# A change to a kernel

A Trainium2 kernel in raw Bass. Each change is traced through the code before it is run; then its result is given, and at the end why.

## The inputs

From the reference program:

~~~python
kernel_name = 'mk_gnn_resnorm_d2_gnn_r8_1b3ecb'
~~~

The reference program's inputs, by name, type and shape:

~~~text
x: float32 [6250, 256]
src: int32 [200000]
dst: int32 [200000]
edge_weight: float32 [200000]
node_vec: float32 [6250]
L0_gnn_gat_w: float32 [256, 256]
L0_gnn_gat_a_src: float32 [4, 64]
L0_gnn_gat_a_tgt: float32 [4, 64]
L0_gnn_gat_b: float32 [256]
L0_gnn_ln_local_g: float32 [256]
L0_gnn_ln_local_b: float32 [256]
L0_gnn_ln_global_g: float32 [256]
L0_gnn_ln_global_b: float32 [256]
L0_gnn_ln2_g: float32 [256]
L0_gnn_ln2_b: float32 [256]
L0_gnn_in_proj_w: float32 [512, 256]
L0_gnn_conv_w: float32 [256, 4]
L0_gnn_conv_b: float32 [256]
L0_gnn_x_proj_w: float32 [48, 256]
L0_gnn_dt_proj_w: float32 [256, 16]
L0_gnn_dt_proj_b: float32 [256]
L0_gnn_A_log: float32 [256, 16]
L0_gnn_D_param: float32 [256]
L0_gnn_out_proj_w: float32 [256, 256]
L0_gnn_wl: float32 [256, 256]
L0_gnn_wg: float32 [256, 256]
L0_gnn_ff1_w: float32 [512, 256]
L0_gnn_ff1_b: float32 [512]
L0_gnn_ff2_w: float32 [256, 512]
L0_gnn_ff2_b: float32 [256]
L1_gnn_W: float32 [256, 256]
L1_gnn_b: float32 [256]
L1_gnn_gamma: float32 [256]
L1_gnn_beta: float32 [256]
~~~

## The kernel

This version passes the check below. Parts that the changes do not touch are left out, as marked.

~~~python
from contextlib import ExitStack
import concourse.bass as bass
from concourse import mybir
F32 = mybir.dt.float32
BF16 = mybir.dt.bfloat16
I32 = mybir.dt.int32
ALU = mybir.AluOpType
ACT = mybir.ActivationFunctionType
AX = mybir.AxisListType
N, E, D = 6250, 200000, 256
HEADS, HD = 4, 64
TP = 125
TILES = N // TP
KB = 8
EDGES_SB = KB * TP
NSB = E // EDGES_SB
W = 48
NA = N + W + 6
ROW = D + HEADS
DSTATE, DCONV, DTR = 16, 4, 16
CH = 500
CT = CH // TP
NCH = -(-N // CH)
NP = NCH * CH
HI, LO = 98, 64
NHIST = HI * LO
SPLITS = 3
EPS = 1e-5
NEG = -3.0e38
class Link:
    def __init__(self, eng, sem):
        self.eng, self.sem, self.n = eng, sem, 0
# ... lines 33 to 36 left out
    def restart(self):
        self.eng.sem_clear(self.sem)
        self.n = 0
# ... lines 40 to 42 left out
    def sb(self, name, shape, dt=F32):
        return self.stack.enter_context(self.nc.sbuf_tensor(self.prefix + name, shape, dt))
    def ps(self, name, shape, dt=F32):
        return self.stack.enter_context(self.nc.psum_tensor(self.prefix + name, shape, dt))
    def sem(self, name):
        self.sems.append(self.nc.alloc_semaphore(self.prefix + name))
        return self.sems[-1]
# ... lines 50 to 52 left out
def rsqrt(v, link, out, value, half, square):
    MAGIC, STEPS = float(0x5F3759DF), 3
    link(v.tensor_scalar(out.bitcast(I32), value.bitcast(I32), 1, None, ALU.logical_shift_right))
    v.tensor_scalar(half, value, -0.5, None, ALU.mult)
    link(v.tensor_scalar(out.bitcast(I32), out.bitcast(I32), -1.0, MAGIC, ALU.mult, ALU.add))
    for _ in range(STEPS):
        link(v.tensor_tensor(square, out, out, ALU.mult))
        link(v.tensor_tensor(square, square, half, ALU.mult))
        link(v.scalar_tensor_tensor(out, square, 1.5, out, ALU.add, ALU.mult))
def tables_block(nc, A, S, K):
    G = 5
    GN = G * TP
    HC = 16
    HSTEPS = E // TP // HC
    with ExitStack() as stack:
        M = Parts(nc, stack, "tab_")
# ... lines 69 to 95 left out
        const_in, weights_in, dst_in, src_in = (M.sem(n) for n in ("const_in", "weights_in", "dst_in", "src_in"))
# ... lines 97 to 104 left out
        link_v, pad_ready, pad_out = M.sem("link_v"), M.sem("pad_ready"), M.sem("pad_out")
# ... lines 106 to 121 left out
                def step(i, last):
                    for par in range(2):
                        sp.wait_ge(proj_copied, i * (2 * G) + (par + 1) * G)
                        sp.dma_start(rows_dram[bass.ds(i * 2 + par, 1)].rearrange("a p j c -> (a p) j c"),
                                     rows[:, par, :, 0:ROW]).then_inc(rows_out[par], 16)
                        sp.wait_ge(rows_maxed, i * 2 + par + 1)
                        sp.dma_start(scores_dram[bass.ds(i * 2 + par, 1)].rearrange("a p j c -> (a p) j c"),
                                     split[:, par].rearrange("p j s h -> p j (s h)")).then_inc(scores_out[par], 16)
                        if not last:
                            sp.dma_start(xt[:, par], xT[:, :, bass.ds((i * 2 + par + 2) * GN, GN)]).then_inc(xt_in[par], 16)
# ... lines 132 to 163 left out
                def step(i, first):
                    for par in range(2):
                        pe.wait_ge(xt_in[par], (i + 1) * 16)
                        for j in range(G):
                            if not (first and par == 0):
                                pe.wait_ge(proj_copied, i * (2 * G) + (par - 1) * G + j + 1)
                            for k in range(2):
                                last = nc.tensor.matmul(psr[j][:, :], xt[:, par, k, j * TP:(j + 1) * TP], waug[:, k],
                                                        start=(k == 0), stop=(k == 1))
                            last.then_inc(proj_done, 1)
# ... lines 174 to 194 left out
                def step(i, first):
                    for par in range(2):
                        if not first:
                            act.wait_ge(rows_out[par], i * 16)
                            act.wait_ge(scores_out[par], i * 16)
                            act.wait_ge(rows_maxed, i * 2 + par - 1)
                        for j in range(G):
                            act.wait_ge(proj_done, i * (2 * G) + par * G + j + 1)
                            act.copy(rows[:, par, j], psr[j][:, :]).then_inc(proj_copied, 1)
# ... lines 204 to 261 left out
def ranks_block(nc, A, S, K):
    PADT = (NP - N) // TP
    with ExitStack() as stack:
        M = Parts(nc, stack, "rank_")
# ... lines 266 to 268 left out
        x_in, z_ready, z_out, rank_ready, scattered, link_v = (
            M.sem(n) for n in ("x_in", "z_ready", "z_out", "rank_ready", "scattered", "link_v"))
# ... lines 271 to 292 left out
def mamba_block(nc, A, S, K):
    ODD = [1.0 / 13, 1.0 / 11, 1.0 / 9, 1.0 / 7, 1.0 / 5, 1.0 / 3]
    with ExitStack() as stack:
        M = Parts(nc, stack, "mam_")
# ... lines 297 to 319 left out
        pos = M.sb("pos", [128, 2, CH])
# ... lines 321 to 335 left out
        params_in, x_in, x_turned, xT_ready = (M.sem(n) for n in ("params_in", "x_in", "x_turned", "xT_ready"))
# ... lines 337 to 342 left out
        y_ready, out_done, out_copied, stored = (M.sem(n) for n in ("y_ready", "out_done", "out_copied", "stored"))
        a_ready, history, init_ready, link_v, link_a = (M.sem(n) for n in ("a_ready", "history", "init_ready", "link_v", "link_a"))
        with nc.Block() as block:
            @block.sync
            def _(sp):
# ... lines 348 to 353 left out
                ys = S.ys.rearrange("(c j p) f -> c p j f", j=CT, p=TP)
                sp.dma_start(xr[:, :, :], xs[0]).then_inc(x_in, 16)
                def step(c, last):
                    if not last:
                        sp.wait_ge(x_turned, c + 1)
                        sp.dma_start(xr[:, :, :], xs[bass.ds(c + 1, 1)].rearrange("a p j f -> (a p) j f")).then_inc(x_in, 16)
                    sp.wait_ge(out_copied, (c + 1) * CT)
                    sp.dma_start(ys[bass.ds(c, 1)].rearrange("a p j f -> (a p) j f"), yrows[:, :, :]).then_inc(stored, 16)
# ... lines 362 to 534 left out
def edge_pass(nc, A, S, K, weighted):
# ... lines 536 to 543 left out
    with ExitStack() as stack:
        M = Parts(nc, stack, "gat_" if weighted else "gcn_")
# ... lines 546 to 554 left out
        psT = [M.ps(f"psT{i}", [128, 512]) for i in range(2)]
        if weighted:
# ... lines 557 to 568 left out
            emax = M.sb("emax", [TP, KB, HEADS])
# ... lines 570 to 589 left out
        link_v, ticks, credited = M.sem("link_v"), M.sem("ticks"), M.sem("credited")
        key_parts_in, key_ready, key_out, keys_in, col_done, col_copied = (
            M.sem(n) for n in ("key_parts_in", "key_ready", "key_out", "keys_in", "col_done", "col_copied"))
        rows_used = weighed if weighted else summed
        def in_rounds(eng, before, step, after):
            turns = eng.value_load(K.rounds[0:1, 0:1], min_val=1, max_val=-(-N // W))
# ... lines 596 to 607 left out
        def hold(eng, sem, value):
            eng.wait_ge(sem, value)
            eng.sem_inc(ticks, 1)
        with nc.Block() as block:
            @block.sync
            def _(sp):
                if weighted:
                    sp.dma_start(degrow[:, :], S.deg[0:N].rearrange("(t p) -> t p", p=TP)).then_inc(key_parts_in, 16)
                    sp.dma_start(noise[:, :], A.node_vec.rearrange("(t p) -> t p", p=TP)).then_inc(key_parts_in, 16)
                    sp.dma_start(tri[:, :], A.tri).then_inc(key_parts_in, 16)
# ... lines 618 to 625 left out
                def step(m, q, u):
                    s = q * 4 + u
                    n = m * 4 + u
                    hold(sp, summed, DONE(n - 4))
                    sp.dma_start(src[:, u], A.src_cols[bass.ds(s, 1)].rearrange("a p k -> (a p) k")).then_inc(src_in[u], 16)
                    sp.dma_start(dst[:, u], A.dst_cols[bass.ds(s, 1)].rearrange("a p k -> (a p) k")).then_inc(dst_in[u], 16)
                    if weighted:
                        hold(sp, b_done, DONE(n - 2))
                        at = sp.value_load(base_i[0:1, bass.ds(s, 1)], min_val=0, max_val=N)
                        sp.dma_start(dstrow[:, u % 2], A.dst[bass.ds(s * EDGES_SB, EDGES_SB)].partition_broadcast(W)
                                     ).then_inc(dstrow_in[u % 2], 16)
                        sp.dma_start(tscore[:, u % 2], S.stgt[bass.ds(at, W), :]).then_inc(tscore_in[u % 2], 16)
                in_rounds(sp, before, step, nothing)
                if weighted:
                    sp.wait_ge(emax_ready, 1)
                    sp.dma_start(S.emax.rearrange("(p a) -> p a", a=1), emax1[:, :]).then_inc(emax_out, 16)
                    sp.wait_ge(emax_out, 16)
                    sp.dma_start(emaxall[:, :], S.emax.partition_broadcast(TP)).then_inc(emax_in, 16)
            @block.gpsimd
            def _(pool):
                pool.wait_ge(credited, 1)
                def step(m, q, u):
                    s = q * 4 + u
                    hold(pool, src_in[u], (m + 1) * 16)
                    hold(pool, rows_used, DONE(m * 4 + u - 4))
                    for k in range(KB):
                        pool.indirect_dma_start(rows[:, u, k, :], None, table,
                                                bass.IndirectOffsetOnAxis(ap=src[:, u, k:k + 1], axis=0)).then_inc(rows_in[u], 16)
                in_rounds(pool, nothing, step, nothing)
            @block.tensor
            def _(pe):
                if weighted:
                    pe.wait_ge(key_ready, 1)
                    nc.tensor.transpose(psT[0][0:TP, 0:TILES], keyrow[:, :],
                                        K.ident[0:TILES, 0:TILES]).then_inc(col_done, 1)
# ... lines 661 to 699 left out
            def _(act):
                if weighted:
                    act.wait_ge(col_done, 1)
                    act.copy(keycol[:, :], psT[0][0:TP, 0:TILES]).then_inc(col_copied, 1)
                act.wait_ge(credited, 1)
                def copy_sums(n, u):
                    act.wait_ge(summed, DONE(n))
                    act.wait_ge(turned, DONE(n - 2))
                    act.copy(part[:, u % 2], psA[u % 2][:, 0:cols]).then_inc(copied, 1)
                def step(m, q, u):
                    n = m * 4 + u
                    if weighted:
                        act.wait_ge(scored, DONE(n))
                        act.wait_ge(summed, DONE(n - 2))
                        act.activation(wrows[:, u % 2, :, D:ROW], expo[:, u % 2], ACT.Exp).then_inc(w_ready, 1)
                    if not (isinstance(q, int) and q == 0 and u == 0):
                        copy_sums(n - 1, (u - 1) % 4)
# ... lines 717 to 720 left out
            def _(v):
# ... lines 722 to 767 left out
                def scores(m, s, u):
# ... lines 769 to 779 left out
                    v.tensor_tensor(expo[:, u % 2], score[:, :, :], bound[:, :, :], ALU.subtract).then_inc(scored, 1)
                    link(v.tensor_tensor(masked[:, :, :], score[:, :, :], outside[:, u].unsqueeze(2).to_broadcast([TP, KB, HEADS]), ALU.add))
                    link(v.tensor_tensor(emax[:, :, :], emax[:, :, :], masked[:, :, :], ALU.max))
                def window(s):
                    return v.value_load(base_i[0:1, bass.ds(s, 1)], min_val=0, max_val=N)
                def add_sums(m, u, at):
                    n = m * 4 + u
                    hold(v, turned, DONE(n))
                    there = K.sums[:, :, bass.ds(at, W)]
                    if weighted:
                        v.tensor_tensor(K.den[:, bass.ds(at, W)], K.den[:, bass.ds(at, W)], psT[u % 2][0:HEADS + 1, 2 * W:3 * W], ALU.add)
                    v.tensor_tensor(there, there, psT[u % 2][:, 0:2 * W].rearrange("p (k w) -> p k w", k=2), ALU.add).then_inc(added, 1)
                    hold(v, added, DONE(n))
                def weigh(m, s, u):
                    v.wait_ge(w_ready, DONE(m * 4 + u))
                    v.tensor_tensor(wrows[:, u % 2, :, 0:D].rearrange("p k (h f) -> p k h f", h=HEADS),
                                    rows[:, u, :, 0:D].rearrange("p k (h f) -> p k h f", h=HEADS),
                                    wrows[:, u % 2, :, D:ROW].unsqueeze(3).to_broadcast([TP, KB, HEADS, HD]), ALU.mult).then_inc(weighed, 1)
                def before(r):
                    link.restart()
                    select(r * QUADS, 0, 0)
                    select(r * QUADS, 1, 1)
                    if weighted:
                        hold(v, keys_in, (r + 1) * 16)
                def step(m, q, u):
                    s = q * 4 + u
                    known = isinstance(s, int)
                    if u == 0:
                        link.restart()
                    if weighted:
                        scores(m, s, u)
                    if not (known and s >= NSB - 2):
                        select(m + (u + 2) // 4, s + 2, (u + 2) % 4)
                    if weighted:
                        weigh(m, s, u)
                    at = None if known and s == 0 else window(s - 1)
                    if weighted:
                        rank_piece(q, u)
                    if at is not None:
                        add_sums(m - (1 if u == 0 else 0), (u - 1) % 4, at)
                    if known and s == NSB - 1:
                        add_sums(m, u, window(s))
                def after(r):
                    link.restart()
                    link(v.tensor_scalar(base[:, :], base[:, :], float(W), float(N), ALU.add, ALU.min))
                    v.tensor_copy(base_i[:, :], base[0:1, :]).then_inc(base_ready, 1)
                in_rounds(v, before, step, after)
                if weighted:
                    link.restart()
                    v.tensor_reduce(emax1[:, :], emax[:, :, :], axis=AX.XY, op=ALU.max).then_inc(emax_ready, 1)
                    v.wait_ge(emax_in, 16)
                    link(v.tensor_reduce(K.emax[:, :], emaxall[:, :], axis=AX.X, op=ALU.max))
        M.close()
def nodes_block(nc, A, S, K):
# ... lines 834 to 839 stand in the diff
        ff1 = M.sb("ff1", [128, 2, 2 * D])
# ... lines 841 to 867 stand in the diff
        var, rstd, half, square = (M.sb(n, [TP, G]) for n in ("var", "rstd", "half", "square"))
        psR = M.ps("psR", [TP, G, 512])
        psT = M.ps("psT", [128, 2, 512])
# ... lines 871 to 892 stand in the diff
                for t, a in ((wgate[:, 0:2], A.wlT), (wgate[:, 2:4], A.wgT), (ff1[:, :, :], A.ff1_wT), (ff2[:, :, :], A.ff2_wT)):
# ... lines 894 to 997 stand in the diff
                v.wait_ge(weights_in, 96)
                def vec(n):
                    return vecs[:, n].unsqueeze(1).to_broadcast([TP, G, D])
                def layer_norm(out, t, gain=None, shift=None, signal=None):
                    for j in range(G):
                        last = v.bn_stats(stats[:, j], t[:, j])
                    link(last)
                    for j in range(G):
                        last = v.bn_aggr(mv[:, j], stats[:, j])
                    link(last)
                    link(v.tensor_scalar(var[:, :], mv[:, :, 1], EPS, None, ALU.add))
                    rsqrt(v, link, rstd[:, :], var[:, :], half[:, :], square[:, :])
                    for j in range(G):
# ... lines 1011 to 1063 stand in the diff
    CHUNKS = N // CN
    with ExitStack() as stack:
        M = Parts(nc, stack, "out_")
        w = M.sb("w", [128, 2, D])
        vec = M.sb("vec", [128, 3, 2])
        dinv = M.sb("dinv", [128, N])
        g = M.sb("g", [128, 2, CN])
        o = M.sb("o", [128, 2, N])
        stats = M.sb("stats", [128, 2, CHUNKS, 6])
        mv = M.sb("mv", [128, 2, 2])
        gain = M.sb("gain", [128, 2])
        shift = M.sb("shift", [128, 2])
        act_o = M.sb("act_o", [128, 2, CN])
        x1 = M.sb("x1", [TP, 2, D])
        res = M.sb("res", [TP, 2, D])
        stat1 = M.sb("stat1", [TP, 2, 6])
        mv1 = M.sb("mv1", [TP, 2, 2])
        y = M.sb("y", [TP, 2, D])
        var, half, square = (M.sb(n, [128, 2]) for n in ("var", "half", "square"))
        rstd = M.sb("rstd", [TP, 2])
        psO = M.ps("psO", [128, 2, 512])
        psT = M.ps("psT", [TP, 2, 512])
        weights_in, dinv_in, g_ready, o_done, scaled, o_ready = (M.sem(n) for n in ("weights_in", "dinv_in", "g_ready", "o_done", "scaled", "o_ready"))
        norm_ready, relu_ready, turned, x1_in, y_ready, stored = (M.sem(n) for n in ("norm_ready", "relu_ready", "turned", "x1_in", "y_ready", "stored"))
        stat_ready, link_v, link_a, ticks = (M.sem(n) for n in ("stat_ready", "link_v", "link_a", "ticks"))
        def hold(eng, sem, value):
            eng.wait_ge(sem, value)
            eng.sem_inc(ticks, 1)
        def chunks(eng, step):
            step(0, True)
            with eng.Fori(1, CHUNKS) as c:
                step(c, False)
        def by_chunk(dram, c):
            return dram.rearrange("(g j p) c -> g p j c", j=2, p=TP)[bass.ds(c, 1)].rearrange("a p j c -> (a p) j c")
        with nc.Block() as block:
            @block.sync
            def _(sp):
                sp.dma_start(w[:, :, :], A.gcn_w.rearrange("(k p) n -> p k n", p=128)).then_inc(weights_in, 16)
                sp.dma_start(vec[:, :, :], A.colvecs).then_inc(weights_in, 16)
                sp.dma_start(dinv[:, :], S.dinv.partition_broadcast(128)).then_inc(dinv_in, 16)
                def step(c, first):
                    if not first:
                        hold(sp, y_ready, c)
                    sp.dma_start(x1[:, :, :], by_chunk(S.x1, c)).then_inc(x1_in, 16)
                    hold(sp, y_ready, c + 1)
                    sp.dma_start(by_chunk(out, c), y[:, :, :]).then_inc(stored, 16)
                chunks(sp, step)
                sp.wait_ge(stored, 16 * CHUNKS)
            @block.tensor
            def _(pe):
                pe.wait_ge(weights_in, 32)
                def product(c, first):
                    if not first:
# ... lines 1117 to 1122 left out
                def turn(c, first):
                    hold(pe, relu_ready, c + 1)
                    if not first:
                        hold(pe, y_ready, c)
                    for j in range(2):
                        for k in range(2):
                            last = nc.tensor.transpose(psT[:, j, k * 128:(k + 1) * 128], act_o[:, k, j * TP:(j + 1) * TP], K.ident[:, :])
                    last.then_inc(turned, 1)
# ... lines 1131 to 1133 left out
            def _(act):
                def bias(c, first):
# ... lines 1136 to 1139 left out
                def relu(c, first):
# ... lines 1141 to 1144 left out
                    last.then_inc(relu_ready, 1)
                act.wait_ge(weights_in, 32)
# ... lines 1147 to 1150 left out
            def _(v):
                link = Link(v, link_v)
                v.wait_ge(dinv_in, 16)
                def scale(c, first):
                    v.wait_ge(o_done, c + 1)
                    v.tensor_tensor(o[:, :, bass.ds(c * CN, CN)], psO[:, :, 0:CN],
                                    dinv[:, bass.ds(c * CN, CN)].unsqueeze(1).to_broadcast([128, 2, CN]), ALU.mult).then_inc(scaled, 1)
# ... lines 1158 to 1170 left out
                v.tensor_tensor(shift[:, :], vec[:, 2], shift[:, :], ALU.subtract).then_inc(norm_ready, 1)
                link.restart()
                def last_norm(c, first):
# ... lines 1174 to 1185 left out
                    if not first:
                        v.wait_ge(stored, c * 16)
# ... lines 1188 to 1192 left out
def build(nc, A, out):
    S, K = Named(), Named()
    S.proj = nc.dram_tensor("proj_rows", (N, ROW), F32).ap()
    S.stgt = nc.dram_tensor("target_scores", (NA, SPLITS * HEADS), BF16).ap()
    S.smax = nc.dram_tensor("source_maxima", (TP * HEADS,), F32).ap()
    S.low = nc.dram_tensor("window_lows", (NSB,), F32).ap()
    S.span = nc.dram_tensor("superblock_widths", (NSB,), F32).ap()
    S.deg = nc.dram_tensor("out_degrees", (NHIST,), F32).ap()
    S.key = nc.dram_tensor("keys", (N,), F32).ap()
    S.rank = nc.dram_tensor("ranks", (N,), I32).ap()
    S.xs = nc.dram_tensor("ordered_rows", (NP, D), F32).ap()
    S.ys = nc.dram_tensor("mamba_rows", (NP, D), F32).ap()
    S.x1 = nc.dram_tensor("x1_rows", (N, D), F32).ap()
    S.x1d = nc.dram_tensor("x1_scaled_rows", (N, D), F32).ap()
    S.dinv = nc.dram_tensor("degree_scales", (N,), F32).ap()
    S.emax = nc.dram_tensor("score_maxima", (TP,), F32).ap()
    with ExitStack() as stack:
        P = Parts(nc, stack, "")
        K.ident = P.sb("ident", [128, 128])
        K.iota = P.sb("iota", [128, 128])
        K.pidx = P.sb("pidx", [128, 1])
        K.steps = P.sb("steps", [1, 132])
        K.low = P.sb("low", [128, NSB])
        K.smax = P.sb("smax", [TP, HEADS])
        K.rounds = P.sb("rounds", [1, 1], I32)
        K.rank = P.sb("rank", [TP, TILES], I32)
        K.smaller = P.sb("smaller", [TP, 4 * TILES])
        K.ties = P.sb("ties", [TP, TILES])
        K.sums = P.sb("sums", [128, 2, NA])
        K.den = P.sb("den", [HEADS + 1, NA])
        K.emax = P.sb("emax", [TP, 1])
# ... lines 1224 to 1232 left out
def layout(inputs):
# ... lines 1234 to 1241 left out
    halves = lambda a: np.ascontiguousarray(a.reshape(2, 128, -1).transpose(1, 0, 2))
# ... lines 1243 to 1273 left out
~~~

## The check

Each version is built for the chip and then run in the instruction-level simulator with its race detector on. The run must end, and the outputs must be finite and agree with the reference within bounds. A version can fail by a data race, a semaphore race, a deadlock, NaN or inf, wrong values, a read of memory that it has not written, or a refusal by the build. The simulator fills memory that was never written with NaN and refuses most reads of bytes that still belong to an earlier tile. The race detector takes semaphore waits and drains, with what follows from them, as order. Queue order serves between TensorE's matmuls and transposes, except in the row-tile case below; on another engine it does not order a compute instruction's write after an earlier compute instruction's read, whatever the distance. It also counts as data races, when nothing orders them, two engines on one PSUM bank and 32-partition quadrant, reads included; two matmuls from different row tiles of one tiling mode into one bank and quadrant; and two Pool instructions in which different Q7 cores both read or both write the same 16 partitions, the cores being counted from each operand's start partition. A wait on an engine's compute instruction covers its earlier compute instructions. Most reads of SBUF or PSUM bytes last written under another tensor's name are refused, padding included.

## Change 1, to the kernel above

~~~diff
--- before.py
+++ after.py
@@ -834,6 +834,9 @@
     G = 2
     GN = G * TP
     GROUPS = N // GN
+    ENTER, MIX, FEED, LEAVE = range(4)
+    TURNS = GROUPS + LEAVE
+    assert TURNS % 4 == 0
     with ExitStack() as stack:
         M = Parts(nc, stack, "node_")
         wgate = M.sb("wgate", [128, 4, D])
@@ -841,27 +844,27 @@
         ff2 = M.sb("ff2", [128, 4, D])
         ff1_b = M.sb("ff1_b", [128, 4])
         vecs = M.sb("vecs", [TP, 8, D])
-        x = M.sb("x", [TP, G, D])
-        ym = M.sb("ym", [TP, G, D])
-        tsc = M.sb("tsc", [TP, G, SPLITS, HEADS], BF16)
-        rank = M.sb("rank", [TP, G], I32)
+        x = M.sb("x", [TP, 4, G, D])
+        ym = M.sb("ym", [TP, 2, G, D])
+        tsc = M.sb("tsc", [TP, 2, G, SPLITS, HEADS], BF16)
+        rank = M.sb("rank", [TP, 2, G], I32)
         sumsT = M.sb("sumsT", [128, 2, GN])
         denT = M.sb("denT", [HEADS + 1, GN])
         eps_e = M.sb("eps_e", [TP, G, HEADS])
         den = M.sb("den", [TP, G, HEADS])
-        count = M.sb("count", [TP, G])
-        dinv = M.sb("dinv", [TP, G])
+        dinv = M.sb("dinv", [TP, 4, G])
         pre = M.sb("pre", [TP, G, D])
         low = M.sb("low", [TP, G, D])
         pos = M.sb("pos", [TP, G, D])
-        hl = M.sb("hl", [TP, G, D])
-        ha = M.sb("ha", [TP, G, D])
+        hl = M.sb("hl", [TP, 2, G, D])
+        ha = M.sb("ha", [TP, 2, G, D])
         gate = M.sb("gate", [TP, G, D])
-        h = M.sb("h", [TP, G, D])
+        h = M.sb("h", [TP, 2, G, D])
         f = M.sb("f", [TP, G, D])
-        x1 = M.sb("x1", [TP, G, D])
-        x1d = M.sb("x1d", [TP, G, D])
-        hT = M.sb("hT", [128, 4, GN])
+        x1 = M.sb("x1", [TP, 2, G, D])
+        x1d = M.sb("x1d", [TP, 2, G, D])
+        gT = M.sb("gT", [128, 4, GN])
+        hT = M.sb("hT", [128, 2, GN])
         rT = M.sb("rT", [128, 4, GN])
         stats = M.sb("stats", [TP, G, 6])
         mv = M.sb("mv", [TP, G, 2])
@@ -871,22 +874,35 @@
         psG = M.ps("psG", [TP, G, 512])
         psF = M.ps("psF", [128, 2, 512])
         GAT_B, LL_G, LL_B, LG_G, LG_B, L2_G, L2_B, FF2_B = range(8)
-        weights_in, x_in, rank_ready, ym_in = (M.sem(n) for n in ("weights_in", "x_in", "rank_ready", "ym_in"))
-        slices_ready, rows_turned, bound_ready, eps_ready = (M.sem(n) for n in ("slices_ready", "rows_turned", "bound_ready", "eps_ready"))
-        pre_ready, elu_ready, normed, hT_done, hT_ready = (M.sem(n) for n in ("pre_ready", "elu_ready", "normed", "hT_done", "hT_ready"))
+        weights_in, rank_ready, stored, dinv_ready = (M.sem(n) for n in ("weights_in", "rank_ready", "stored", "dinv_ready"))
+        x_in = [M.sem(f"x_in{i}") for i in range(4)]
+        tsc_in = [M.sem(f"tsc_in{i}") for i in range(2)]
+        ym_in = [M.sem(f"ym_in{i}") for i in range(2)]
+        slices_ready, rows_turned, bound_ready, eps_ready, rows_used = (
+            M.sem(n) for n in ("slices_ready", "rows_turned", "bound_ready", "eps_ready", "rows_used"))
+        pre_ready, elu_ready, normed, g_turned, g_copied = (M.sem(n) for n in ("pre_ready", "elu_ready", "normed", "g_turned", "g_copied"))
         gate_done, gate_ready, h_ready, h_turned, h_copied = (M.sem(n) for n in ("gate_done", "gate_ready", "h_ready", "h_turned", "h_copied"))
-        ff1_done, relu_ready, ff2_done, x1_ready, x1_turned, x1_copied = (M.sem(n) for n in (
-            "ff1_done", "relu_ready", "ff2_done", "x1_ready", "x1_turned", "x1_copied"))
-        stored, link_v, link_a, ticks, sums_taken = (M.sem(n) for n in ("stored", "link_v", "link_a", "ticks", "sums_taken"))
+        ff1_done, relu_ready, ff2_done, ff2_used, x1_ready, x1_turned, x1_copied = (M.sem(n) for n in (
+            "ff1_done", "relu_ready", "ff2_done", "ff2_used", "x1_ready", "x1_turned", "x1_copied"))
+        link_v, link_a, ticks = (M.sem(n) for n in ("link_v", "link_a", "ticks"))
         def hold(eng, sem, value):
             eng.wait_ge(sem, value)
             eng.sem_inc(ticks, 1)
-        def groups(eng, step):
-            step(0, True)
-            with eng.Fori(1, GROUPS) as g:
-                step(g, False)
-        def by_group(dram):
-            return dram.rearrange("(g j p) c -> g p j c", j=G, p=TP)
+        def turns(eng, turn):
+            def run(i, u):
+                known = isinstance(i, int)
+                turn(i, u, lambda lag: not known or 0 <= i - lag < GROUPS)
+            for u in range(4):
+                run(u, u)
+            with eng.Fori(1, TURNS // 4 - 1) as q:
+                for u in range(4):
+                    run(q * 4 + u, u)
+            for u in range(4):
+                run(TURNS - 4 + u, u)
+        def by_group(dram, g):
+            return dram.rearrange("(g j p) c -> g p j c", j=G, p=TP)[bass.ds(g, 1)].rearrange("a p j c -> (a p) j c")
+        def later(i, n):
+            return not isinstance(i, int) or i >= n
         with nc.Block() as block:
             @block.sync
             def _(sp):
@@ -894,104 +910,150 @@
                     sp.dma_start(t, a.rearrange("(k p) n -> p k n", p=128)).then_inc(weights_in, 16)
                 sp.dma_start(ff1_b[:, :], A.ff1_b).then_inc(weights_in, 16)
                 sp.dma_start(vecs[:, :, :], A.rowvecs.partition_broadcast(TP)).then_inc(weights_in, 16)
-                def step(g, first):
-                    if not first:
-                        hold(sp, x1_ready, g)
-                    sp.dma_start(x[:, :, :], by_group(A.x)[bass.ds(g, 1)].rearrange("a p j c -> (a p) j c")).then_inc(x_in, 16)
-                    sp.dma_start(tsc[:, :, :, :].rearrange("p j s h -> p j (s h)"), by_group(S.stgt[0:N])[bass.ds(g, 1)].rearrange("a p j c -> (a p) j c")).then_inc(x_in, 16)
-                    hold(sp, x1_ready, g + 1)
-                    sp.dma_start(by_group(S.x1)[bass.ds(g, 1)].rearrange("a p j c -> (a p) j c"), x1[:, :, :]).then_inc(stored, 16)
-                    sp.dma_start(by_group(S.x1d)[bass.ds(g, 1)].rearrange("a p j c -> (a p) j c"), x1d[:, :, :]).then_inc(stored, 16)
-                    with nc.allow_non_contiguous_dma(reason="one value a node"):
-                        sp.dma_start(by_group(S.dinv.rearrange("(n c) -> n c", c=1))[bass.ds(g, 1)].rearrange("a p j c -> (a p) j c"),
-                                     dinv[:, :].unsqueeze(2)).then_inc(stored, 16)
-                groups(sp, step)
+                def load(g, u):
+                    sp.dma_start(x[:, u], by_group(A.x, g)).then_inc(x_in[u], 16)
+                    sp.dma_start(tsc[:, u % 2].rearrange("p j s h -> p j (s h)"), by_group(S.stgt[0:N], g)).then_inc(tsc_in[u % 2], 16)
+                load(0, 0)
+                def turn(i, u, on):
+                    if on(ENTER) and not (isinstance(i, int) and i + 1 >= GROUPS):
+                        if later(i, 1):
+                            hold(sp, bound_ready, i)
+                        if later(i, 3):
+                            hold(sp, x1_ready, i - 2)
+                        load(i + 1, (u + 1) % 4)
+                    if on(FEED):
+                        g = i - FEED
+                        hold(sp, x1_ready, g + 1)
+                        sp.dma_start(by_group(S.x1, g), x1[:, u % 2]).then_inc(stored, 16)
+                        sp.dma_start(by_group(S.x1d, g), x1d[:, u % 2]).then_inc(stored, 16)
+                        with nc.allow_non_contiguous_dma(reason="one value a node"):
+                            sp.dma_start(by_group(S.dinv.rearrange("(n c) -> n c", c=1), g),
+                                         dinv[:, (u - FEED) % 4].unsqueeze(2)).then_inc(stored, 16)
+                turns(sp, turn)
                 sp.wait_ge(stored, 48 * GROUPS)
             @block.gpsimd
             def _(pool):
-                def step(g, first):
-                    if not first:
-                        hold(pool, x1_ready, g)
-                    pool.tensor_copy(rank[:, :], K.rank[:, bass.ds(g * G, G)]).then_inc(rank_ready, 1)
-                    hold(pool, rank_ready, g + 1)
-                    for j in range(G):
-                        pool.indirect_dma_start(ym[:, j, :], None, S.ys, bass.IndirectOffsetOnAxis(ap=rank[:, j:j + 1], axis=0)).then_inc(ym_in, 16)
-                groups(pool, step)
+                def turn(i, u, on):
+                    if on(ENTER):
+                        if later(i, 2):
+                            hold(pool, rows_used, i - 1)
+                        pool.tensor_copy(rank[:, u % 2], K.rank[:, bass.ds(i * G, G)]).then_inc(rank_ready, 1)
+                        hold(pool, rank_ready, i + 1)
+                        for j in range(G):
+                            pool.indirect_dma_start(ym[:, u % 2, j, :], None, S.ys,
+                                                    bass.IndirectOffsetOnAxis(ap=rank[:, u % 2, j:j + 1], axis=0)).then_inc(ym_in[u % 2], 16)
+                turns(pool, turn)
             @block.tensor
             def _(pe):
                 pe.wait_ge(weights_in, 96)
-                def step(g, first):
-                    hold(pe, slices_ready, g + 1)
-                    if not first:
-                        pe.wait_ge(x1_copied, g)
-                    for j in range(G):
-                        for half in range(2):
-                            nc.tensor.transpose(psR[:, j, half * 128:(half + 1) * 128], sumsT[:, half, j * TP:(j + 1) * TP], K.ident[:, :])
-                        last = nc.tensor.transpose(psR[:, j, D:D + HEADS + 1], denT[:, j * TP:(j + 1) * TP], K.ident[0:HEADS + 1, 0:HEADS + 1])
-                    last.then_inc(rows_turned, 1)
-                    hold(pe, normed, g + 1)
-                    for j in range(G):
-                        for k in range(4):
-                            row = (hl, ha)[k // 2][:, j, (k % 2) * 128:(k % 2 + 1) * 128]
-                            last = nc.tensor.transpose(psT[:, k // 2, (k % 2) * GN + j * TP:(k % 2) * GN + (j + 1) * TP], row, K.ident[0:TP, 0:TP])
-                    last.then_inc(hT_done, 1)
-                    hold(pe, hT_ready, g + 1)
-                    for j in range(G):
-                        for k in range(4):
-                            last = nc.tensor.matmul(psG[:, j, 0:D], hT[:, k, j * TP:(j + 1) * TP], wgate[:, k], start=(k == 0), stop=(k == 3))
-                    last.then_inc(gate_done, 1)
-                    hold(pe, h_ready, g + 1)
-                    for j in range(G):
-                        for k in range(2):
-                            last = nc.tensor.transpose(psT[:, 0, k * GN + j * TP:k * GN + (j + 1) * TP], h[:, j, k * 128:(k + 1) * 128], K.ident[0:TP, 0:TP])
-                    last.then_inc(h_turned, 1)
-                    hold(pe, h_copied, g + 1)
-                    for m in range(4):
-                        for k in range(2):
-                            last = nc.tensor.matmul(psF[:, m // 2, (m % 2) * GN:(m % 2 + 1) * GN], ff1[:, k, m * 128:(m + 1) * 128], hT[:, k],
-                                                    start=(k == 0), stop=(k == 1))
-                    last.then_inc(ff1_done, 1)
-                    hold(pe, relu_ready, g + 1)
-                    for j in range(G):
-                        for k in range(4):
-                            last = nc.tensor.matmul(psG[:, j, 0:D], rT[:, k, j * TP:(j + 1) * TP], ff2[:, k], start=(k == 0), stop=(k == 3))
-                    last.then_inc(ff2_done, 1)
-                    hold(pe, x1_ready, g + 1)
-                    for j in range(G):
-                        for k in range(2):
-                            last = nc.tensor.transpose(psT[:, 0, k * GN + j * TP:k * GN + (j + 1) * TP], x1d[:, j, k * 128:(k + 1) * 128], K.ident[0:TP, 0:TP])
-                    last.then_inc(x1_turned, 1)
-                groups(pe, step)
+                small = K.ident[0:TP, 0:TP]
+                def turn(i, u, on):
+                    if on(ENTER):
+                        hold(pe, slices_ready, i + 1)
+                        if later(i, 1):
+                            hold(pe, rows_used, i)
+                        for j in range(G):
+                            for k in range(2):
+                                nc.tensor.transpose(psR[:, j, k * 128:(k + 1) * 128], sumsT[:, k, j * TP:(j + 1) * TP], K.ident[:, :])
+                            last = nc.tensor.transpose(psR[:, j, D:D + HEADS + 1], denT[:, j * TP:(j + 1) * TP], K.ident[0:HEADS + 1, 0:HEADS + 1])
+                        last.then_inc(rows_turned, 1)
+                    if on(MIX):
+                        s = (u - MIX) % 2
+                        hold(pe, normed, i - MIX + 1)
+                        if later(i, LEAVE + 1):
+                            hold(pe, x1_copied, i - LEAVE)
+                        for j in range(G):
+                            for k in range(4):
+                                row = (hl, ha)[k // 2][:, s, j, (k % 2) * 128:(k % 2 + 1) * 128]
+                                last = nc.tensor.transpose(psT[:, k // 2, (k % 2) * GN + j * TP:(k % 2) * GN + (j + 1) * TP], row, small)
+                        last.then_inc(g_turned, 1)
+                        hold(pe, g_copied, i - MIX + 1)
+                        if later(i, FEED + 1):
+                            hold(pe, ff2_used, i - FEED)
+                        for j in range(G):
+                            for k in range(4):
+                                last = nc.tensor.matmul(psG[:, j, 0:D], gT[:, k, j * TP:(j + 1) * TP], wgate[:, k], start=(k == 0), stop=(k == 3))
+                        last.then_inc(gate_done, 1)
+                    if on(FEED):
+                        g = i - FEED
+                        s = (u - FEED) % 2
+                        hold(pe, h_ready, g + 1)
+                        for j in range(G):
+                            for k in range(2):
+                                last = nc.tensor.transpose(psT[:, 0, k * GN + j * TP:k * GN + (j + 1) * TP], h[:, s, j, k * 128:(k + 1) * 128], small)
+                        last.then_inc(h_turned, 1)
+                        hold(pe, h_copied, g + 1)
+                        for m in range(4):
+                            for k in range(2):
+                                last = nc.tensor.matmul(psF[:, m // 2, (m % 2) * GN:(m % 2 + 1) * GN], ff1[:, k, m * 128:(m + 1) * 128], hT[:, k],
+                                                        start=(k == 0), stop=(k == 1))
+                        last.then_inc(ff1_done, 1)
+                        hold(pe, relu_ready, g + 1)
+                        if on(MIX):
+                            hold(pe, gate_ready, i - MIX + 1)
+                        for j in range(G):
+                            for k in range(4):
+                                last = nc.tensor.matmul(psG[:, j, 0:D], rT[:, k, j * TP:(j + 1) * TP], ff2[:, k], start=(k == 0), stop=(k == 3))
+                        last.then_inc(ff2_done, 1)
+                    if on(LEAVE):
+                        g = i - LEAVE
+                        s = (u - LEAVE) % 2
+                        hold(pe, x1_ready, g + 1)
+                        if on(FEED):
+                            hold(pe, h_copied, i - FEED + 1)
+                        for j in range(G):
+                            for k in range(2):
+                                last = nc.tensor.transpose(psT[:, 1, k * GN + j * TP:k * GN + (j + 1) * TP], x1d[:, s, j, k * 128:(k + 1) * 128], small)
+                        last.then_inc(x1_turned, 1)
+                turns(pe, turn)
             @block.scalar
             def _(act):
                 link = Link(act, link_a)
                 halves = lambda t: t.rearrange("p (k n) -> p k n", k=2)
                 act.wait_ge(weights_in, 96)
-                def step(g, first):
-                    link.restart()
+                def slices(g, first):
+                    if not first:
+                        hold(act, rows_turned, g)
                     act.copy(sumsT[:, :, :], K.sums[:, :, bass.ds(g * GN, GN)])
                     act.copy(denT[:, :], K.den[:, bass.ds(g * GN, GN)]).then_inc(slices_ready, 1)
-                    act.wait_ge(bound_ready, g + 1)
-                    act.activation(eps_e[:, :, :], den[:, :, :], ACT.Exp, scale=-1.0, bias=K.emax[:, 0:1]).then_inc(eps_ready, 1)
-                    act.wait_ge(pre_ready, g + 1)
-                    act.activation(pos[:, :, :], pre[:, :, :], ACT.Relu)
-                    act.activation(low[:, :, :], low[:, :, :], ACT.Exp).then_inc(elu_ready, 1)
-                    act.wait_ge(hT_done, g + 1)
-                    for kk in range(2):
-                        last = act.copy(hT[:, 2 * kk:2 * kk + 2], halves(psT[:, kk, 0:2 * GN]))
-                    last.then_inc(hT_ready, 1)
-                    act.wait_ge(gate_done, g + 1)
-                    link(act.activation(gate[:, :, :], psG[:, :, 0:D], ACT.Exp, scale=-1.0))
-                    act.activation(gate[:, :, :], gate[:, :, :], ACT.Copy, bias=1.0).then_inc(gate_ready, 1)
-                    act.wait_ge(h_turned, g + 1)
-                    act.copy(hT[:, 0:2], halves(psT[:, 0, 0:2 * GN])).then_inc(h_copied, 1)
-                    act.wait_ge(ff1_done, g + 1)
-                    for m in range(4):
-                        last = act.activation(rT[:, m], psF[:, m // 2, (m % 2) * GN:(m % 2 + 1) * GN], ACT.Relu, bias=ff1_b[:, m:m + 1])
-                    last.then_inc(relu_ready, 1)
-                    hold(act, x1_turned, g + 1)
-                    act.copy(K.sums[:, :, bass.ds(g * GN, GN)], halves(psT[:, 0, 0:2 * GN])).then_inc(x1_copied, 1)
-                groups(act, step)
+                slices(0, True)
+                def turn(i, u, on):
+                    if u == 0:
+                        link.restart()
+                    if on(MIX):
+                        g = i - MIX
+                        act.wait_ge(g_turned, g + 1)
+                        for k in range(2):
+                            last = act.copy(gT[:, 2 * k:2 * k + 2], halves(psT[:, k, 0:2 * GN]))
+                        last.then_inc(g_copied, 1)
+                    if on(ENTER):
+                        act.wait_ge(bound_ready, i + 1)
+                        act.activation(eps_e[:, :, :], den[:, :, :], ACT.Exp, scale=-1.0, bias=K.emax[:, 0:1]).then_inc(eps_ready, 1)
+                        if not (isinstance(i, int) and i + 1 >= GROUPS):
+                            slices(i + 1, False)
+                    if on(MIX):
+                        g = i - MIX
+                        act.wait_ge(gate_done, g + 1)
+                        if later(i, 2):
+                            act.wait_ge(h_ready, g)
+                        act.activation(gate[:, :, :], psG[:, :, 0:D], ACT.Tanh, scale=0.5).then_inc(gate_ready, 1)
+                    if on(ENTER):
+                        act.wait_ge(pre_ready, i + 1)
+                        act.activation(pos[:, :, :], pre[:, :, :], ACT.Relu)
+                        act.activation(low[:, :, :], low[:, :, :], ACT.Exp).then_inc(elu_ready, 1)
+                    if on(FEED):
+                        g = i - FEED
+                        act.wait_ge(h_turned, g + 1)
+                        act.copy(hT[:, :, :], halves(psT[:, 0, 0:2 * GN])).then_inc(h_copied, 1)
+                        act.wait_ge(ff1_done, g + 1)
+                        for m in range(4):
+                            last = act.activation(rT[:, m], psF[:, m // 2, (m % 2) * GN:(m % 2 + 1) * GN], ACT.Relu, bias=ff1_b[:, m:m + 1])
+                        last.then_inc(relu_ready, 1)
+                    if on(LEAVE):
+                        g = i - LEAVE
+                        hold(act, x1_turned, g + 1)
+                        act.copy(K.sums[:, :, bass.ds(g * GN, GN)], halves(psT[:, 1, 0:2 * GN])).then_inc(x1_copied, 1)
+                turns(act, turn)
             @block.vector
             def _(v):
                 link = Link(v, link_v)
@@ -1011,53 +1073,70 @@
                         last = v.tensor_scalar(out[:, j], t[:, j], mv[:, j, 0:1], rstd[:, j:j + 1], ALU.subtract, ALU.mult)
                     link(last)
                     if gain is not None:
-                        link(v.tensor_tensor(out[:, :, :], out[:, :, :], vec(gain), ALU.mult))
-                        last = v.tensor_tensor(out[:, :, :], out[:, :, :], vec(shift), ALU.add)
+                        link(v.tensor_tensor(out, out, vec(gain), ALU.mult))
+                        last = v.tensor_tensor(out, out, vec(shift), ALU.add)
                         last.then_inc(signal, 1) if signal is not None else link(last)
-                def step(g, first):
-                    link.restart()
-                    v.wait_ge(x_in, (g + 1) * 32)
-                    link(v.tensor_reduce(den[:, :, :], tsc[:, :, :, :].rearrange("p j s h -> p j h s"), axis=AX.X, op=ALU.add))
-                    link(v.tensor_tensor(den[:, :, :], den[:, :, :], K.smax[:, :].unsqueeze(1).to_broadcast([TP, G, HEADS]), ALU.add))
-                    v.scalar_tensor_tensor(den[:, :, :], den[:, :, :], 0.2, den[:, :, :], ALU.mult, ALU.max).then_inc(bound_ready, 1)
-                    v.wait_ge(ym_in, (g + 1) * 16 * G)
-                    link(v.tensor_tensor(ha[:, :, :], x[:, :, :], ym[:, :, :], ALU.add))
-                    layer_norm(ha, ha, LG_G, LG_B)
-                    v.wait_ge(rows_turned, g + 1)
-                    v.wait_ge(eps_ready, g + 1)
-                    if not first:
-                        v.wait_ge(stored, g * 48)
-                    link(v.scalar_tensor_tensor(den[:, :, :], eps_e[:, :, :], 1e-16, psR[:, :, D:D + HEADS], ALU.mult, ALU.add))
-                    link(v.tensor_scalar(var[:, :], psR[:, :, D + HEADS], 1.0, None, ALU.add))
-                    rsqrt(v, link, dinv[:, :], var[:, :], half[:, :], square[:, :])
-                    link(v.tensor_scalar(den[:, :, :], den[:, :, :], 1e-37, None, ALU.max))
-                    link(v.reciprocal(den[:, :, :], den[:, :, :]))
-                    link(v.tensor_tensor(pre[:, :, :].rearrange("p j (h f) -> p j h f", h=HEADS),
-                                         psR[:, :, 0:D].rearrange("p j (h f) -> p j h f", h=HEADS),
-                                         den[:, :, :].unsqueeze(3).to_broadcast([TP, G, HEADS, HD]), ALU.mult))
-                    link(v.tensor_tensor(pre[:, :, :], pre[:, :, :], x[:, :, :], ALU.add))
-                    link(v.tensor_tensor(pre[:, :, :], pre[:, :, :], vec(GAT_B), ALU.add))
-                    v.tensor_scalar(low[:, :, :], pre[:, :, :], 0.0, None, ALU.min).then_inc(pre_ready, 1)
-                    v.wait_ge(elu_ready, g + 1)
-                    link(v.scalar_tensor_tensor(hl[:, :, :], low[:, :, :], -1.0, pos[:, :, :], ALU.add, ALU.add))
-                    layer_norm(hl, hl, LL_G, LL_B, normed)
-                    v.wait_ge(normed, g + 1)
-                    link(v.tensor_tensor(h[:, :, :], hl[:, :, :], ha[:, :, :], ALU.subtract))
-                    v.wait_ge(gate_ready, g + 1)
-                    link(v.reciprocal(gate[:, :, :], gate[:, :, :]))
-                    link(v.tensor_tensor(h[:, :, :], h[:, :, :], gate[:, :, :], ALU.mult))
-                    v.tensor_tensor(h[:, :, :], h[:, :, :], ha[:, :, :], ALU.add).then_inc(h_ready, 1)
-                    v.wait_ge(h_ready, g + 1)
-                    link(v.tensor_tensor(x1[:, :, :], h[:, :, :], vec(FF2_B), ALU.add))
-                    v.wait_ge(ff2_done, g + 1)
-                    link(v.tensor_tensor(f[:, :, :], x1[:, :, :], psG[:, :, 0:D], ALU.add))
-                    layer_norm(f, f, L2_G, L2_B)
-                    link(v.tensor_tensor(f[:, :, :], f[:, :, :], x[:, :, :], ALU.add))
-                    layer_norm(x1, f)
-                    for j in range(G):
-                        last = v.tensor_scalar(x1d[:, j], x1[:, j], dinv[:, j:j + 1], None, ALU.mult)
-                    last.then_inc(x1_ready, 1)
-                groups(v, step)
+                def turn(i, u, on):
+                    if u == 0:
+                        link.restart()
+                    if on(ENTER):
+                        xg, hag, hlg = x[:, u], ha[:, u % 2], hl[:, u % 2]
+                        hold(v, x_in[u], (i - u + 4) * 4)
+                        hold(v, tsc_in[u % 2], (i - u % 2 + 2) * 8)
+                        if later(i, 2):
+                            hold(v, g_turned, i - 1)
+                        link(v.tensor_reduce(den[:, :, :], tsc[:, u % 2].rearrange("p j s h -> p j h s"), axis=AX.X, op=ALU.add))
+                        link(v.tensor_tensor(den[:, :, :], den[:, :, :], K.smax[:, :].unsqueeze(1).to_broadcast([TP, G, HEADS]), ALU.add))
+                        v.scalar_tensor_tensor(den[:, :, :], den[:, :, :], 0.2, den[:, :, :], ALU.mult, ALU.max).then_inc(bound_ready, 1)
+                        v.wait_ge(ym_in[u % 2], (i - u % 2 + 2) * 8 * G)
+                        link(v.tensor_tensor(hag, xg, ym[:, u % 2], ALU.add))
+                        layer_norm(hag, hag, LG_G, LG_B)
+                        hold(v, rows_turned, i + 1)
+                        hold(v, eps_ready, i + 1)
+                        if later(i, 4):
+                            hold(v, stored, (i - 3) * 48)
+                        link(v.scalar_tensor_tensor(den[:, :, :], eps_e[:, :, :], 1e-16, psR[:, :, D:D + HEADS], ALU.mult, ALU.add))
+                        link(v.tensor_scalar(var[:, :], psR[:, :, D + HEADS], 1.0, None, ALU.add))
+                        rsqrt(v, link, dinv[:, u], var[:, :], half[:, :], square[:, :])
+                        link(v.tensor_scalar(den[:, :, :], den[:, :, :], 1e-37, None, ALU.max))
+                        link(v.reciprocal(den[:, :, :], den[:, :, :]))
+                        v.tensor_tensor(pre[:, :, :].rearrange("p j (h f) -> p j h f", h=HEADS),
+                                        psR[:, :, 0:D].rearrange("p j (h f) -> p j h f", h=HEADS),
+                                        den[:, :, :].unsqueeze(3).to_broadcast([TP, G, HEADS, HD]), ALU.mult).then_inc(rows_used, 1)
+                        hold(v, rows_used, i + 1)
+                        link(v.tensor_tensor(pre[:, :, :], pre[:, :, :], xg, ALU.add))
+                        link(v.tensor_tensor(pre[:, :, :], pre[:, :, :], vec(GAT_B), ALU.add))
+                        v.tensor_scalar(low[:, :, :], pre[:, :, :], 0.0, None, ALU.min).then_inc(pre_ready, 1)
+                    if on(MIX):
+                        s = (u - MIX) % 2
+                        if later(i, MIX + 2):
+                            hold(v, h_turned, i - MIX - 1)
+                        link(v.tensor_tensor(h[:, s], hl[:, s], ha[:, s], ALU.subtract))
+                        hold(v, gate_ready, i - MIX + 1)
+                        link(v.scalar_tensor_tensor(h[:, s], gate[:, :, :], 1.0, h[:, s], ALU.add, ALU.mult))
+                        v.scalar_tensor_tensor(h[:, s], h[:, s], 0.5, ha[:, s], ALU.mult, ALU.add).then_inc(h_ready, 1)
+                    if on(ENTER):
+                        hold(v, elu_ready, i + 1)
+                        link(v.scalar_tensor_tensor(hlg, low[:, :, :], -1.0, pos[:, :, :], ALU.add, ALU.add))
+                        layer_norm(hlg, hlg, LL_G, LL_B, normed)
+                    if on(FEED):
+                        g = i - FEED
+                        s = (u - FEED) % 2
+                        if later(i, FEED + 2):
+                            hold(v, stored, (g - 1) * 48)
+                            hold(v, x1_turned, g - 1)
+                        hold(v, h_ready, g + 1)
+                        link(v.tensor_tensor(f[:, :, :], h[:, s], vec(FF2_B), ALU.add))
+                        hold(v, ff2_done, g + 1)
+                        v.tensor_tensor(f[:, :, :], f[:, :, :], psG[:, :, 0:D], ALU.add).then_inc(ff2_used, 1)
+                        hold(v, ff2_used, g + 1)
+                        layer_norm(f[:, :, :], f[:, :, :], L2_G, L2_B)
+                        link(v.tensor_tensor(f[:, :, :], f[:, :, :], x[:, (u - FEED) % 4], ALU.add))
+                        layer_norm(x1[:, s], f[:, :, :])
+                        for j in range(G):
+                            last = v.tensor_scalar(x1d[:, s, j], x1[:, s, j], dinv[:, (u - FEED) % 4, j:j + 1], None, ALU.mult)
+                        last.then_inc(x1_ready, 1)
+                turns(v, turn)
         M.close()
 def output_block(nc, A, S, K, out):
     CN = 2 * TP
~~~

### Trace

1. The diff, hunk by hunk.
 - Constants: `ENTER, MIX, FEED, LEAVE = range(4)`, `TURNS = GROUPS + LEAVE`.
 - Buffers: `x` and `dinv` get 4 slots. `ym, tsc, rank, hl, ha, h, x1, x1d` get 2. `hT` is split into `gT` and `hT`, and `count` goes.
 - Semaphores: `x_in` ×4, `tsc_in` ×2, `ym_in` ×2, new `rows_used`, `g_turned`, `g_copied`, `ff2_used`, `dinv_ready`. `stored` stays single. `turns` replaces `groups`.
 - Sync: loads run one group ahead, stores follow in FEED.
 - Pool: two-slot gather.
 - PE: four stages, with psT bank 1 for LEAVE and psG shared by MIX and FEED.
 - ACT: staged, with Tanh replacing Exp plus one.
 - Vector: staged, with `h` formed from tanh.

2. Loop bounds. N=6250, GN=250, GROUPS=25, TURNS=28, so the assert holds. Turns 0..3 are unrolled, `Fori(1, 6)` gives i=4..23, and then 24..27 are unrolled. In the loop every lag lies in 1..23, so the always-true `on` is right. Turn 24 has all four stages; 25 drops ENTER, 26 drops MIX, 27 drops FEED. Waits that sit inside a dropped stage need a second look.

3. Loads. `x_in[u]` at i=0 waits for (0-0+4)*4=16, and at i=5 (u=1) for 32. `tsc_in` at i=5 waits for (5-1+2)*8=48, the third use of slot 1. `ym_in` at i=5 waits for 6*16=96, which is three groups of two DMAs. `load(i+1)` overwrites x slot (i+1)%4 of group i-3; `hold(sp, x1_ready, i - 2)` covers that group. `bound_ready >= i` covers tsc of group i-1. Each of these semaphores has one group outstanding. Closed.

4. Pool. `hold(pool, rows_used, i - 1)` covers vector's read of `ym` for group i-2, and vector had already waited for those gathers, which frees `rank` too. Closed.

5. Is `stored` sound now that stores overlap? Sync, FEED: `hold(sp, x1_ready, g + 1)`, then three stores, each `.then_inc(stored, 16)`. Sync never waits on `stored` before the end. Vector, ENTER: `hold(v, stored, (i - 3) * 48)` for i>=4, before `rsqrt` rewrites `dinv[:, u]`.
 - By hand: vector turn 2 finishes group 0 (x1_ready 1), and sync issues its three stores. Vector turn 3 finishes group 1 (x1_ready 2). Its FEED has `later(i, FEED + 2)` false at i=3, so no `stored` wait stands there. Sync may then issue three more stores on the same semaphore.
 - Vector turn 4 waits for 48, meaning group 0. Up to 96 is in flight, so part of group 1's increments can make up the 48 while group 0's dinv store still reads slot 0.

6. Does queue order on sync rescue that wait? The Trainium skill's DMA page states that completion is not FIFO per issuing engine, and that two DMAs in flight sharing one semaphore let a wait pass before the first has fully landed; it asks for one semaphore per in-flight slot. A middle trip, i=12: 9*48=432 is meant as groups 0..8, while group 9's stores may already be issued (x1_ready 10 came in turn 11). The last confirmed total was 8*48, from turn 11. Forty-eight of ninety-six possible increments satisfy it. The FEED wait `(g - 1) * 48` is the same number as ENTER's, so it adds nothing. The old code waited for g*48 before the next `x1_ready`, with only one group outstanding. The suspicion stands: different increments can meet this wait, from turn 4 on.

7. psT. MIX writes banks 0 and 1. Bank 1's earlier reader is ACT's LEAVE copy, covered by `hold(pe, x1_copied, i - LEAVE)`; bank 0's is the `hT` copy, covered by `h_copied`. LEAVE at turn i writes bank 1 after `if on(FEED): hold(pe, h_copied, ...)`, whose ACT instruction follows ACT's LEAVE copy of turn i-1. At turn 27 FEED is off: PE waits only for `x1_ready` 25. ACT's turn-26 copy out of `psT[:, 1]` (group 23) signals `x1_copied` 24, which nothing waits for. Vector's `x1_ready` 25 depends on ff2_done, h_ready, stored and x1_turned, none of which follows that copy. An unordered PE write against an ACT read in one bank: a data race at the tail.

8. psG. The gate product waits for `ff2_used` i-2, and ff2 waits for `gate_ready` under `on(MIX)`. At turn 26 MIX is off, so no `ff2_used` wait precedes ff2 of group 24. Its waits are h_ready 25 (vector turn 25 MIX, ahead of vector's FEED there), h_copied 25 and relu_ready 25. None covers vector's turn-25 read of psG for group 23, which signals ff2_used 24. That is another unordered bank access at the tail.

9. Other reuse. `hold(v, g_turned, i - 1)` frees hl and ha from PE, and later vector links cover vector's own reads. `h_turned` frees h; `x1_turned` g-1 frees x1d from PE. psR is freed by `rows_used` i, sumsT by `rows_turned`, and `gate` by ACT's `h_ready` wait. gT, hT and rT are freed by g_turned, h_turned and ff1_done, because each follows the earlier matmuls. MIX reads hl without a `normed` wait, but vector's links in between cover it; at turn 1 ENTER's links do. Closed.

10. Waiting cycles. PE turn i MIX needs `normed` i from vector turn i-1. ACT copies gT before it waits for bound_ready i+1. Vector's ENTER needs rows_turned i+1, which PE gives before MIX. `gate_done` needs ff2_used i-2 from vector turn i-1. PE FEED needs relu_ready, and ACT reaches it after pre_ready of vector turn i. Sync issues load(i+1) before its FEED wait. No cycle.

11. Values. sigmoid(z) = 0.5(1+tanh(z/2)); `scale=0.5`, then (gate+1)*(hl-ha), then *0.5+ha agrees with the removed reciprocal form. PSUM stays at 2+2+2+2 banks. SBUF growth is about 20 KiB, far from the limit for the printed names.

12. Weighing. Three faults stand: the shared `stored` count from turn 4 in every later turn, the psG overlap at turn 26, and the psT bank 1 overlap at turn 27. The first is met about twenty turns earlier and concerns which increments can satisfy a wait. The forecast is a semaphore race on `stored`; if same-queue store increments were taken as ordered, the tail data races would remain.

Verdict before the run: it fails with a semaphore race (chance of passing: 4 in 100).

### Result

The version failed with a semaphore race.

~~~text
SemaphoreRace: DVE (I-6211) waits for semaphore $102 node_stored >= 48, which can be met by SP (I-4149) (incremented it to 16), SP (I-4150) (incremented it to 32), SP (I-4151) (incremented it to 48) and also by SP (I-4160) (incremented it to 64), SP (I-4161) (incremented it to 80), SP (I-4162) (incremented it to 96): on hardware the wait may pass after either.
~~~

## Trying a fix

Steps 5 and 6 found it: DVE's first `stored` wait, for 48, is meant for group 0 (SP I-4149 to I-4151), but group 1 (I-4160 to I-4162) also feeds `node_stored`. Split the count by slot; steps 7 and 8 name the two missing tail waits, also supplied.

~~~diff
--- before.py
+++ after.py
@@ -875,5 +875,6 @@
         psF = M.ps("psF", [128, 2, 512])
         GAT_B, LL_G, LL_B, LG_G, LG_B, L2_G, L2_B, FF2_B = range(8)
-        weights_in, rank_ready, stored, dinv_ready = (M.sem(n) for n in ("weights_in", "rank_ready", "stored", "dinv_ready"))
+        weights_in, rank_ready, dinv_ready = (M.sem(n) for n in ("weights_in", "rank_ready", "dinv_ready"))
+        stored = [M.sem(f"stored{i}") for i in range(2)]
         x_in = [M.sem(f"x_in{i}") for i in range(4)]
         tsc_in = [M.sem(f"tsc_in{i}") for i in range(2)]
@@ -925,11 +926,12 @@
                         g = i - FEED
                         hold(sp, x1_ready, g + 1)
-                        sp.dma_start(by_group(S.x1, g), x1[:, u % 2]).then_inc(stored, 16)
-                        sp.dma_start(by_group(S.x1d, g), x1d[:, u % 2]).then_inc(stored, 16)
+                        sp.dma_start(by_group(S.x1, g), x1[:, u % 2]).then_inc(stored[u % 2], 16)
+                        sp.dma_start(by_group(S.x1d, g), x1d[:, u % 2]).then_inc(stored[u % 2], 16)
                         with nc.allow_non_contiguous_dma(reason="one value a node"):
                             sp.dma_start(by_group(S.dinv.rearrange("(n c) -> n c", c=1), g),
-                                         dinv[:, (u - FEED) % 4].unsqueeze(2)).then_inc(stored, 16)
+                                         dinv[:, (u - FEED) % 4].unsqueeze(2)).then_inc(stored[u % 2], 16)
                 turns(sp, turn)
-                sp.wait_ge(stored, 48 * GROUPS)
+                for s in range(2):
+                    sp.wait_ge(stored[s], 48 * ((GROUPS + 1 - s) // 2))
             @block.gpsimd
             def _(pool):
@@ -992,4 +994,6 @@
                         if on(MIX):
                             hold(pe, gate_ready, i - MIX + 1)
+                        else:
+                            hold(pe, ff2_used, g)
                         for j in range(G):
                             for k in range(4):
@@ -1002,4 +1006,6 @@
                         if on(FEED):
                             hold(pe, h_copied, i - FEED + 1)
+                        else:
+                            hold(pe, x1_copied, g)
                         for j in range(G):
                             for k in range(2):
@@ -1095,5 +1101,5 @@
                         hold(v, eps_ready, i + 1)
                         if later(i, 4):
-                            hold(v, stored, (i - 3) * 48)
+                            hold(v, stored[u % 2], (i - u % 2 - 2) * 24)
                         link(v.scalar_tensor_tensor(den[:, :, :], eps_e[:, :, :], 1e-16, psR[:, :, D:D + HEADS], ALU.mult, ALU.add))
                         link(v.tensor_scalar(var[:, :], psR[:, :, D + HEADS], 1.0, None, ALU.add))
@@ -1124,5 +1130,5 @@
                         s = (u - FEED) % 2
                         if later(i, FEED + 2):
-                            hold(v, stored, (g - 1) * 48)
+                            hold(v, stored[s], (g - s) * 24)
                             hold(v, x1_turned, g - 1)
                         hold(v, h_ready, g + 1)
~~~

Group g's stores follow `x1_ready` g+1, hence vector's FEED wait for group g-2 on the same semaphore, so no uncounted increment can precede it. The counts are 48 at turns 4 and 5, 96 at 6 and 7, and 624 and 576 at the end. The tail waits ask for `ff2_used` 24 and `x1_copied` 24, both signalled one turn earlier, so no cycle arises. One more semaphore is used. A reuse fault hidden by the early stop is the main risk. Chance of passing: 85 in 100.

The patched version passed the check.

The pass confirms the parity split: both vector waits count only groups that have no newer uncounted store in flight on the same semaphore. It cures the fault and gives up no store overlap, for one more semaphore. The two tail holds were never tested alone, so their need rests on steps 7 and 8. Sync could instead wait for `stored` before each new group of stores, at the cost of that overlap. The patched version was not run on a chip.

## Why change 1 failed

The Trainium skill's DMA page decides the case: one semaphore per in-flight slot. Before the change, `v.wait_ge(stored, g * 48)` covered every store issued before the next `x1_ready`, so one semaphore was enough.

A run on a chip could go wrong (not run): the page says such a wait can pass early, so vector could overwrite `x1[:, s]` while a store still reads it.

The trace in hindsight. The forecast was right, and steps 5 and 6 decided it.

Step 6, "so it adds nothing": in turns 25 and 26 ENTER is off, so the FEED wait stands alone there. Step 12, "in every later turn": vector waits on `stored` only in turns 4 to 26; turn 27 has only LEAVE.

The tail overlaps of steps 7 and 8 are not in the message, and no run showed them. The patched version orders both.

To carry over. When a software pipeline lets a second group of DMAs be issued before the first is waited for, check whether increments of the second can help meet a wait that is meant for the first. An increment that the wait does not count is safe when it is ordered after the wait, or after the increments that the wait counts. Where neither holds, give each in-flight slot its own semaphore, or let the wait count both groups. Also check the unrolled tail turns for waits dropped with a stage.
